# Set-up chunk reordered around the factor pipeline, and filler matmuls added to the last recurrent chunk

A Trainium2 kernel in raw Bass, reviewed for correctness before it was run.

## The reference

~~~python
import numpy as np
import jax
import jax.numpy as jnp
def _softmax(x, axis=-1):
    return jax.nn.softmax(x, axis=axis)
def _gelu(x):
    return jax.nn.gelu(x, approximate=True)
def _silu(x):
    return jax.nn.silu(x)
def _sigmoid(x):
    return jax.nn.sigmoid(x)
def _layernorm(x, axis=-1, eps=1e-05):
    m = jnp.mean(x, axis=axis, keepdims=True)
    v = jnp.var(x, axis=axis, keepdims=True)
    return (x - m) / jnp.sqrt(v + eps)
def _scatter_add(tgt, idx, src, axis=0):
    return tgt.at[idx].add(src)
def _segment_sum(src, seg, n):
    return jax.ops.segment_sum(src, seg, n)
kernel_name = 'mk_cond_resid_d2_seqx_r2_2d6c65'
def setup_inputs(seed: int=0):
    np.random.seed(seed)
    _w = jnp.asarray
    def _rec_inputs():
        import jax
        import jax.numpy as jnp
        _rk = jax.random.key(seed)
        x = -0.0003929 + 0.9999 * jax.random.normal(jax.random.fold_in(_rk, 1), (16, 512, 512), jnp.float32)
        _lenS = 512 - jax.random.randint(jax.random.fold_in(_rk, 7), (16,), 0, max(1, 512 // 4) + 1, jnp.int32)
        _lenS2 = 512 - jax.random.randint(jax.random.fold_in(_rk, 8), (16,), 0, max(1, 512 // 4) + 1, jnp.int32)
        cond_1024 = 0.00386106 + 1.00199 * jax.random.normal(jax.random.fold_in(_rk, 11), (16, 512), jnp.float32)
        return (x, cond_1024)
    x, cond_1024 = _rec_inputs()
    def _L0_cond_setup():
        import jax, jax.numpy as jnp
        import numpy as np
        RANK = 8
        LN_EPS = 1e-05
        key = jax.random.key(seed)
        ks = jax.random.split(key, 8)
        B, T, D = (16, 512, 512)
        A = 512
        I = 512
        OUT = D * RANK * 4
        s = 0.02
        return {'x': jax.random.normal(ks[0], (B, T, D), jnp.float32), 'ada_emb': jax.random.normal(ks[1], (B, A), jnp.float32), 'base_up': jax.random.normal(ks[2], (D, D), jnp.float32) * s, 'base_down': jax.random.normal(ks[3], (D, D), jnp.float32) * s, 'ln_gamma': jnp.ones((A,), jnp.float32), 'ln_beta': jnp.zeros((A,), jnp.float32), 'W1': jax.random.normal(ks[4], (A, I), jnp.float32) / np.sqrt(A), 'bias1': jnp.zeros((I,), jnp.float32), 'W2': jax.random.normal(ks[5], (I, OUT), jnp.float32) / np.sqrt(I), 'bias2': jnp.zeros((OUT,), jnp.float32)}
    _L0_cond_all = _L0_cond_setup()
    _L0_cond_in = {k: v for k, v in _L0_cond_all.items() if k in ('base_up', 'base_down', 'ln_gamma', 'ln_beta', 'W1', 'bias1', 'W2', 'bias2')}
    del _L0_cond_all
    def _L1_cond_setup():
        import jax, jax.numpy as jnp
        import numpy as np
        N, T, D, H = (128, 128, 512, 512)
        key = jax.random.key(seed)
        k1, k2, k3, k4 = jax.random.split(key, 4)
        x = jax.random.normal(k1, (N, T, D), dtype=jnp.float32)
        h0 = jax.random.normal(k2, (N, H), dtype=jnp.float32)
        Wx = jax.random.normal(k3, (D, H), dtype=jnp.float32) / jnp.sqrt(jnp.float32(D))
        Wh = jax.random.normal(k4, (H, H), dtype=jnp.float32) / jnp.sqrt(jnp.float32(H))
        b = jnp.zeros((H,), dtype=jnp.float32)
        return {'x': x, 'h0': h0, 'Wx': Wx, 'Wh': Wh, 'b': b}
    _L1_cond_all = _L1_cond_setup()
    _L1_cond_in = {k: v for k, v in _L1_cond_all.items() if k in ('Wx', 'Wh', 'b')}
    del _L1_cond_all
    return {'x': x, 'cond_1024': cond_1024, 'L0_cond_base_up': _L0_cond_in['base_up'], 'L0_cond_base_down': _L0_cond_in['base_down'], 'L0_cond_ln_gamma': _L0_cond_in['ln_gamma'], 'L0_cond_ln_beta': _L0_cond_in['ln_beta'], 'L0_cond_W1': _L0_cond_in['W1'], 'L0_cond_bias1': _L0_cond_in['bias1'], 'L0_cond_W2': _L0_cond_in['W2'], 'L0_cond_bias2': _L0_cond_in['bias2'], 'L1_cond_Wx': _L1_cond_in['Wx'], 'L1_cond_Wh': _L1_cond_in['Wh'], 'L1_cond_b': _L1_cond_in['b']}
def reference(x, cond_1024, L0_cond_base_up, L0_cond_base_down, L0_cond_ln_gamma, L0_cond_ln_beta, L0_cond_W1, L0_cond_bias1, L0_cond_W2, L0_cond_bias2, L1_cond_Wx, L1_cond_Wh, L1_cond_b):
    import jax
    import jax.numpy as jnp
    def _L0_cond_ref(x, ada_emb, base_up, base_down, ln_gamma, ln_beta, W1, bias1, W2, bias2):
        import jax, jax.numpy as jnp
        import numpy as np
        RANK = 8
        LN_EPS = 1e-05
        B, T, D = x.shape
        R = RANK
        mu = jnp.mean(ada_emb, axis=-1, keepdims=True)
        var = jnp.mean(jnp.square(ada_emb - mu), axis=-1, keepdims=True)
        c = (ada_emb - mu) / jnp.sqrt(var + LN_EPS) * ln_gamma + ln_beta
        h = jax.nn.gelu(c @ W1 + bias1, approximate=False)
        w = h @ W2 + bias2
        a1, b1, a2, b2 = [t.reshape(B, D, R) for t in jnp.split(w, 4, axis=-1)]
        u = jnp.einsum('btd,bdr->btr', x, a2)
        mid = jnp.einsum('btd,dl->btl', x, base_down) + jnp.einsum('btr,blr->btl', u, b2)
        mid = jax.nn.gelu(mid, approximate=False)
        v = jnp.einsum('blr,btl->btr', b1, mid)
        out = jnp.einsum('btl,kl->btk', mid, base_up) + jnp.einsum('bkr,btr->btk', a1, v)
        return x + out
    def _L1_cond_ref(x, h0, Wx, Wh, b):
        import jax, jax.numpy as jnp
        import numpy as np
        N, T, D, H = (128, 128, 512, 512)
        xW = jnp.einsum('ntd,dh->nth', x, Wx) + b
        def step(prev_h, xw_t):
            next_h = jnp.tanh(xw_t + prev_h @ Wh)
            return (next_h, next_h)
        _, hs = jax.lax.scan(step, h0, jnp.swapaxes(xW, 0, 1))
        return jnp.swapaxes(hs, 0, 1)
    x = x + _L0_cond_ref(x, cond_1024, L0_cond_base_up, L0_cond_base_down, L0_cond_ln_gamma, L0_cond_ln_beta, L0_cond_W1, L0_cond_bias1, L0_cond_W2, L0_cond_bias2)
    x = x + _L1_cond_ref(x, cond_1024, L1_cond_Wx, L1_cond_Wh, L1_cond_b)
    return x
_drawn_inputs = setup_inputs
def setup_inputs(seed=0):
    import zlib
    import numpy as np
    out = dict(_drawn_inputs(seed))
    spreads = {'L0_cond_ln_gamma': (1.0, 0.2),
     'L0_cond_ln_beta': (0.0, 0.1),
     'L0_cond_bias1': (0.0, 0.1),
     'L0_cond_bias2': (0.0, 0.1),
     'L1_cond_b': (0.0, 0.8)}
    factors = {'L0_cond_base_up': 3.8, 'L0_cond_base_down': 3.737, 'L1_cond_Wx': 8.0, 'L1_cond_Wh': 8.0}
    for name, (base, spread) in spreads.items():
        noise = np.random.default_rng([zlib.crc32(name.encode()), seed]).standard_normal(out[name].shape)
        drawn = base * np.exp(spread * noise) if base else spread * noise
        out[name] = jnp.asarray(drawn.astype(out[name].dtype))
    for name, factor in factors.items():
        out[name] = (out[name] * factor).astype(out[name].dtype)
    return out
~~~

## The kernel before

This version passed the check below.

~~~python
from contextlib import ExitStack
import concourse.bass as bass
from concourse import mybir
P = 128
F32 = mybir.dt.float32
F32R = mybir.dt.float32r
BF16 = mybir.dt.bfloat16
U32 = mybir.dt.uint32
ALU = mybir.AluOpType
ACT = mybir.ActivationFunctionType
AX = mybir.AxisListType
RANK = 8
LN_EPS = 1e-5
PARTS = 3
GROUPS = 2
REPS = 2
HI, LO = 0, 1
PASSES = ((HI, HI), (HI, LO), (LO, HI))
BULK_BANKS = 6
BANK_XT = (0, 1, 3, 4)
BANK_Y = (2, 5, 0, 1)
BANK_U = 2
BANK_MID = (3, 4, 5, 0)
BANK_V = 1
BANK_OUT = (2, 3, 4, 5)
BANK_XW = (0, 1, 2, 3)
def portions(costs, shares):
    total, out, i, at = sum(costs), [], 0, 0.0
    for n in range(len(shares)):
        first, end = i, total * sum(shares[:n + 1]) / sum(shares)
        while i < len(costs) and at + costs[i] / 2 <= end:
            at += costs[i]
            i += 1
        out.append((first, i if n < len(shares) - 1 else len(costs)))
    return out
def dense_items(kt, rank):
    main = [[(m, k, p) for k in range(kt) for p in range(len(PASSES))] for m in range(kt)]
    low = [[(m, g, -1 - w) for g in range(GROUPS) for w in (HI, LO)] for m in range(kt)]
    if rank:
        items = main[0] + main[1][:6] + low[0] + main[1][6:] + low[1]
    else:
        items = main[0][:9] + main[1][:9] + main[0][9:] + main[1][9:]
    for m in range(2, kt):
        items += main[m] + (low[m] if rank else [])
    return items
XT_SLOT = (0, 0, 1, 1)
Y_SLOT = (0, 1, 2, 2)
U_SLOT = (2, 3, 3, 4)
V_SLOT = (14, 14, 15, 15)
MID_SLOTS = (4, (0.5,) + (1,) * 9)
OUT_SLOTS = (16, (1,) * 9)
XW_SLOTS = (25, (1,) * 6 + (0.7,))
XLO_AT = (0, 0, 1, 2)
XALL_AT = (3, 7, 9, 11)
def build(nc: bass.Bass, x, cond, down, up, gamma, beta, w1, bias1, w2, bias2, wx, wh, b, y):
    B, T, D = x.shape
    KT = D // P
    TC = 512 // B
    NC = T // TC
    HT = KT // 2
    COLS = B * TC
    JB = P // TC
    JT = B // JB
    GB = B // GROUPS
    GC = GB * TC
    QUARTER = D * RANK
    W2C = P * RANK
    HALVES = 2 * 4 * KT
    assert COLS == 512 and GB * RANK * REPS == P and NC % 2 == 0 and KT == JT == 4 and TC == 32
    with ExitStack() as ctx:
        def sb(name, shape, dt=F32):
            return ctx.enter_context(nc.sbuf_tensor(name, shape, dt))
        def psum(name, shape, dt=F32):
            return ctx.enter_context(nc.psum_tensor(name, shape, dt))
        def sem(name):
            return ctx.enter_context(nc.semaphore(name))
        down_s = sb("down_s", [P, 2, KT, D], F32R)
        up_s = sb("up_s", [P, 2, KT, D], F32R)
        wx_s = sb("wx_s", [P, 2, KT, D], F32R)
        wh_s = sb("wh_s", [P, PARTS, KT, D], BF16)
        a2_s = sb("a2_s", [P, 2, KT, GROUPS, P], F32R)
        b1_s = sb("b1_s", [P, 2, KT, GROUPS, P], F32R)
        b2_s = sb("b2_s", [P, 2, GROUPS, D], F32R)
        a1_s = sb("a1_s", [P, 2, GROUPS, D], F32R)
        RING = 4
        work = sb("work", [P, RING + 2, KT * 512])
        x1 = work[:, 0:2, :].rearrange("p s (k n) -> p s k n", k=KT)
        xw = work[:, 2:4, :].rearrange("p s (k n) -> p s k n", k=KT)
        xn = work[:, 4, :].rearrange("p (j n) -> p j n", j=JT)
        yn = work[:, 5, :].rearrange("p (j n) -> p j n", j=JT)
        stage = sb("stage", [P, 2, KT, D])
        act_s = sb("act_s", [P, 2, KT, COLS], F32R)
        mid_s = sb("mid_s", [P, 2, KT, COLS], F32R)
        gel = sb("gel", [P, 2, COLS])
        rank = sb("rank", [P, COLS])
        rank_hi = sb("rank_hi", [P, COLS], F32R)
        rank_s = sb("rank_s", [P, COLS], F32R)
        mask = sb("mask", [P, COLS], U32)
        mask_b = sb("mask_b", [P, 2, GB])
        mask_i = sb("mask_i", [P, GB], U32)
        negsel = sb("negsel", [P, 1])
        ident = sb("ident", [P, P])
        z = sb("z", [P, KT, B])
        hf = sb("hf", [P, 4, KT, B])
        hs = sb("hs", [P, KT, PARTS, B], BF16)
        seen = sb("seen", [P, 1])
        hrem = sb("hrem", [P, KT, B])
        w2_s = (act_s, mid_s)
        w1_f = work[:, RING, :].rearrange("p (k n) -> p k n", k=KT)
        wrow = work[0:2 * B, 5, :].rearrange("b (s n) -> b s n", s=2)
        cn = work[0:B, 5, 0:2 * D].rearrange("b (s d) -> b s d", s=2)
        vecs = work[0:4 * KT, 5, 2 * D:2 * D + P]
        ln = sb("ln", [B, 8])
        cT = sb("cT", [P, KT, B])
        hT = sb("hT", [P, KT, B])
        h_s = sb("h_s", [P, KT, 2, B], F32R)
        fold = sb("fold", [2 * B, B])
        vT = sb("vT", [P, 4, KT])
        bias2T = sb("bias2T", [P, 4, KT, RANK])
        fac = sb("fac", [P, 2, GROUPS, REPS, GB, RANK])
        rec = psum("rec", [P, 2, 512])
        R = [rec[:, f, 0:HT * 4 * B].rearrange("p (m j b) -> p m j b", m=HT, j=4) for f in range(2)]
        bulk = psum("bulk", [P, BULK_BANKS, 512])
        cond_in = sem("cond_in")
        vec_in = sem("vec_in")
        vec_tr = sem("vec_tr")
        vT_done = sem("vT_done")
        small_in = sem("small_in")
        w1_in = sem("w1_in")
        stage_in = [sem(f"stage_in{i}") for i in range(2)]
        w2_in = [sem(f"w2_in{i}") for i in range(RING)]
        x_in = [sem(f"x_in{j}") for j in range(JT)]
        y_out = [sem(f"y_out{j}") for j in range(JT)]
        pool_set = sem("pool_set")
        chain = sem("chain")
        sqrt_done = sem("sqrt_done")
        cond_tr = sem("cond_tr")
        cT_done = sem("cT_done")
        hT_mm = sem("hT_mm")
        hT_done = sem("hT_done")
        up_tr = sem("up_tr")
        up_split = sem("up_split")
        w_hi = sem("w_hi")
        w_split = sem("w_split")
        fold_set = sem("fold_set")
        h_split = sem("h_split")
        w2_hi = sem("w2_hi")
        w2_lo = sem("w2_lo")
        row_hi = sem("row_hi")
        row_mm = sem("row_mm")
        row_done = sem("row_done")
        fac_mm = sem("fac_mm")
        fac_done = sem("fac_done")
        fac_tr = sem("fac_tr")
        fac_split = sem("fac_split")
        y_tr = sem("y_tr")
        x_tr = sem("x_tr")
        u_mm = sem("u_mm")
        mid_mm = sem("mid_mm")
        v_mm = sem("v_mm")
        out_mm = sem("out_mm")
        xw_mm = sem("xw_mm")
        rec_mm = sem("rec_mm")
        y_done = sem("y_done")
        xhi_done = sem("xhi_done")
        xlo_done = sem("xlo_done")
        rank_sel = sem("rank_sel")
        rank_rnd = sem("rank_rnd")
        rank_done = sem("rank_done")
        gel_done = sem("gel_done")
        mid_done = sem("mid_done")
        x_all = sem("x_all")
        x1_done = sem("x1_done")
        x1hi_done = sem("x1hi_done")
        x1lo_done = sem("x1lo_done")
        xw_done = sem("xw_done")
        z_done = sem("z_done")
        tanh_done = sem("tanh_done")
        rem_done = sem("rem_done")
        h_done = sem("h_done")
        xw_placed = sem("xw_placed")
        sum_done = sem("sum_done")
        w2_v = w2.rearrange("(k p) n -> p k n", p=P)
        W2_TILES = [(q, dt) for q in (2, 3, 1, 0) for dt in range(KT)]
        LAST = len(W2_TILES) - 1
        def turned(n):
            return rec[:, n % 2, 512 - GROUPS * P:512]
        def need(eng, s, n):
            if not isinstance(n, int) or n > 0:
                eng.wait_ge(s, n)
        def dma_x(eng, c, j):
            eng.dma_start(xn[:, j, :], x[j * JB:(j + 1) * JB, bass.ds(c * TC, TC), :]).then_inc(x_in[j], 16)
        block = ctx.enter_context(nc.Block())
        def plan(rank, first, shares):
            items = dense_items(KT, rank)
            parts = portions([1 if p >= 0 else 0.5 for _, _, p in items], shares)
            ends = {max(i for i, it in enumerate(items) if it[0] == m): m for m in range(KT)}
            starts = {min(i for i, it in enumerate(items) if it[0] == m): m for m in range(KT)}
            at = {m: first + next(n for n, (a, z) in enumerate(parts) if a <= i < z) for i, m in ends.items()}
            by_slot = {first + n: range(*part) for n, part in enumerate(parts)}
            return items, by_slot, starts, ends, at
        MID, OUT, XW = plan(True, *MID_SLOTS), plan(True, *OUT_SLOTS), plan(False, *XW_SLOTS)
        MID_AT, OUT_AT, XW_AT = MID[-1], OUT[-1], XW[-1]
        def tile_at(at, t):
            return [m for m in range(KT) if at[m] == t]
        def run_chunks(eng, chunk):
            chunk(-1, 0, recur=False, y_on=False)
            chunk(0, 0, y_on=False)
            with eng.Fori(0, (NC - 2) // 2) as i:
                chunk(i * 2 + 1, 1)
                chunk(i * 2 + 2, 0)
            chunk(NC - 1, 1, bulk_on=False)
            chunk(NC, 0, recur=False, bulk_on=False)
        @block.sync
        def _(sp):
            sp.dma_start(cn[:, 0, :], cond).then_inc(cond_in, 16)
            for v, vec in enumerate((gamma, beta, bias1, b)):
                sp.dma_start(vecs[v * KT:(v + 1) * KT, :], vec.rearrange("(k p) -> k p", p=P)).then_inc(vec_in, 16)
            for q in range(4):
                sp.dma_start(bias2T[:, q], bias2[q * QUARTER:(q + 1) * QUARTER].rearrange(
                    "(k p r) -> p k r", p=P, r=RANK)).then_inc(small_in, 16)
            sp.dma_start(w1_f, w1.rearrange("(k p) n -> p k n", p=P)).then_inc(w1_in, 16)
            def load_w2(n):
                q, dt = W2_TILES[n // 2]
                if n >= RING:
                    sp.wait_ge(w2_lo, n - RING + 1)
                c0 = q * QUARTER + dt * W2C + n % 2 * 512
                sp.dma_start(work[:, n % RING, :].rearrange("p (k n) -> p k n", k=KT),
                             w2_v[:, :, c0:c0 + 512]).then_inc(w2_in[n % RING], 16)
            def load_w(slot, w):
                sp.dma_start(stage[:, slot], w.rearrange("(k p) n -> p k n", p=P)).then_inc(stage_in[slot], 16)
            for n in range(RING):
                load_w2(n)
            load_w(1, up)
            for n in range(RING, RING + 2):
                load_w2(n)
            load_w(0, down)
            for n in range(RING + 2, HALVES - RING):
                load_w2(n)
            sp.wait_ge(hT_mm, 1)
            for j in range(JT):
                dma_x(sp, 0, j)
            for n in range(HALVES - RING, HALVES):
                load_w2(n)
            sp.wait_ge(w_split, 1)
            load_w(0, wx)
            sp.wait_ge(up_tr, KT)
            load_w(1, wh)
            def next_x(c):
                sp.wait_ge(x_tr, c * KT)
                for j in range(JT):
                    dma_x(sp, c, j)
            def store_y(c):
                for j in range(JT):
                    sp.wait_ge(y_done, c * JT + j + 1)
                    sp.dma_start(y[j * JB:(j + 1) * JB, bass.ds(c * TC, TC), :], yn[:, j, :]).then_inc(y_out[j], 16)
            next_x(1)
            next_x(2)
            with sp.Fori(0, NC - 3) as c:
                next_x(c + 3)
                store_y(c)
            for c in range(NC - 3, NC):
                store_y(c)
            for j in range(JT):
                sp.wait_ge(y_out[j], 16 * NC)
        @block.gpsimd
        def _(pool):
            nc.gpsimd.memset(ident[:], 0.0).then_inc(pool_set, 1)
            nc.gpsimd.memset(mask_b[:], 1.0).then_inc(pool_set, 1)
            pool.wait_ge(pool_set, 2)
            nc.gpsimd.affine_select(out=ident[:], in_=ident[:], compare_op=ALU.not_equal, fill=1.0, base=0,
                                    pattern=[[-1, P]], channel_multiplier=1).then_inc(pool_set, 1)
            for rep in range(REPS):
                m = mask_b[:, rep, :]
                base = -rep * GB * RANK
                nc.gpsimd.affine_select(out=m, in_=m, compare_op=ALU.is_ge, fill=0.0, base=base,
                                        pattern=[[-RANK, GB]], channel_multiplier=1).then_inc(pool_set, 1)
                pool.wait_ge(pool_set, 4 + 2 * rep)
                nc.gpsimd.affine_select(out=m, in_=m, compare_op=ALU.is_ge, fill=0.0, base=RANK - 1 - base,
                                        pattern=[[RANK, GB]], channel_multiplier=-1).then_inc(pool_set, 1)
            for n, dst in enumerate((down_s, wx_s)):
                pool.wait_ge(w_hi, n + 1)
                nc.gpsimd.tensor_tensor(dst[:, LO], stage[:, 0], dst[:, HI].bitcast(F32),
                                        ALU.subtract).then_inc(w_split, 1)
            pool.wait_ge(stage_in[1], 32)
            nc.gpsimd.tensor_copy(wh_s[:, 0], stage[:, 1]).then_inc(w_split, 1)
            pool.wait_ge(w_split, 3)
            nc.gpsimd.tensor_tensor(stage[:, 1], stage[:, 1], wh_s[:, 0], ALU.subtract).then_inc(w_split, 1)
            pool.wait_ge(w_split, 4)
            nc.gpsimd.tensor_copy(wh_s[:, 1], stage[:, 1]).then_inc(w_split, 1)
            pool.wait_ge(w_split, 5)
            nc.gpsimd.tensor_tensor(wh_s[:, 2], stage[:, 1], wh_s[:, 1], ALU.subtract).then_inc(w_split, 1)
            def chunk(c, par, recur=True, bulk_on=True, y_on=True):
                if not recur:
                    return
                for t in range(TC):
                    n = c * TC + t
                    if t == 0:
                        need(pool, x1lo_done, (c + 1) * KT)
                    pool.wait_ge(tanh_done, 2 * n + 2)
                    xs = x1[:, par].rearrange("p k (b t) -> p k b t", t=TC)[:, :, :, t]
                    nc.gpsimd.tensor_tensor(xs, xs, hf[:, t % 4], ALU.add).then_inc(sum_done, 1)
            run_chunks(pool, chunk)
        @block.scalar
        def _(act):
            act.wait_ge(chain, 5)
            nc.scalar.activation(ln[:, 4:5], ln[:, 3:4], ACT.Sqrt).then_inc(sqrt_done, 1)
            def w2_high(n):
                act.wait_ge(w2_in[n % RING], 16 * (n // RING + 1))
                if n >= 2:
                    act.wait_ge(row_hi, n - 1)
                    act.wait_ge(w2_lo, n - 1)
                nc.scalar.copy(w2_s[n % 2][:, HI].rearrange("p k n -> p (k n)"), work[:, n % RING, :]).then_inc(w2_hi, 1)
            w2_high(0)
            w2_high(1)
            act.wait_ge(hT_mm, 1)
            act.wait_ge(vT_done, 1)
            for m in range(KT):
                h1 = bulk[:, 1, m * B:(m + 1) * B]
                nc.scalar.activation(hT[:, m, :], h1, ACT.Gelu, bias=vT[:, 2, m:m + 1])
                last = nc.scalar.activation(h_s[:, m, HI, :], h1, ACT.Gelu, bias=vT[:, 2, m:m + 1])
            last.then_inc(hT_done, 1)
            for n in range(HALVES):
                if n + 2 < HALVES:
                    w2_high(n + 2)
                act.wait_ge(row_mm, n + 1)
                if n >= 4:
                    act.wait_ge(fac_mm, n // 2 - 1)
                nc.scalar.copy(wrow[:, n // 2 % 2, n % 2 * 512:n % 2 * 512 + 512],
                               bulk[0:2 * B, 2 + n % 2, :]).then_inc(row_done, 1)
                if n == RING + 2:
                    act.wait_ge(stage_in[0], 16)
                    nc.scalar.copy(down_s[:, HI], stage[:, 0]).then_inc(w_hi, 1)
            def place(par, t, f):
                nc.scalar.activation(R[f][:, :, 3, :],
                                     xw[:, par].rearrange("p k (b t) -> p k b t", t=TC)[:, f * HT:(f + 1) * HT, :, t],
                                     ACT.Copy).then_inc(xw_placed, 1)
            def chunk(c, par, recur=True, bulk_on=True, y_on=True):
                nxt, np_ = c + 1, 1 - par if recur else par
                for t in range(TC):
                    for f in range(2) if recur else ():
                        n = c * TC + t
                        half = slice(f * HT, (f + 1) * HT)
                        act.wait_ge(z_done, 2 * n + f + 1)
                        nc.scalar.activation(hs[:, half, 0, :], z[:, half], ACT.Tanh)
                        if f == 0 and not (isinstance(n, int) and n < 4):
                            act.wait_ge(sum_done, n - 3)
                        nc.scalar.activation(hf[:, t % 4, half], z[:, half], ACT.Tanh).then_inc(tanh_done, 1)
                    for f in range(2) if recur and t + 1 < TC else ():
                        if t == 0 and f == 1:
                            act.wait_ge(xw_done, (c + 1) * KT)
                        place(par, t + 1, f)
                    for k in tile_at(XT_SLOT, t) if bulk_on else ():
                        act.wait_ge(x_tr, nxt * KT + k + 1)
                        if k == 0:
                            need(act, xw_mm, nxt * KT)
                        nc.scalar.copy(act_s[:, HI, k], bulk[:, BANK_XT[k], :]).then_inc(xhi_done, 1)
                    for j in tile_at(Y_SLOT, t - 1) if y_on else ():
                        act.wait_ge(y_tr, (c - 1) * JT + j + 1)
                        nc.scalar.copy(yn[:, j, :], bulk[:, BANK_Y[j], :]).then_inc(y_done, 1)
                    if y_on and recur and t == TC - 1:
                        for j in range(JT):
                            act.wait_ge(y_out[j], 16 * c)
                    if not bulk_on:
                        continue
                    if not recur and t == U_SLOT[-1]:
                        act.wait_ge(stage_in[0], 32)
                        nc.scalar.copy(wx_s[:, HI], stage[:, 0]).then_inc(w_hi, 1)
                    for m in tile_at(MID_AT, t):
                        act.wait_ge(mid_mm, nxt * KT + m + 1)
                        need(act, mid_done, nxt * KT + m - 1)
                        if m == 0:
                            need(act, out_mm, nxt * KT)
                        nc.scalar.activation(gel[:, m % 2], bulk[:, BANK_MID[m], :], ACT.Gelu)
                        nc.scalar.activation(mid_s[:, HI, m], bulk[:, BANK_MID[m], :],
                                             ACT.Gelu).then_inc(gel_done, 1)
                    for m in tile_at(OUT_AT, t - 1):
                        act.wait_ge(x1_done, nxt * KT + m + 1)
                        nc.scalar.copy(act_s[:, HI, m], x1[:, np_, m]).then_inc(x1hi_done, 1)
                    for m in tile_at(XW_AT, t):
                        if m == KT - 1:
                            continue
                        act.wait_ge(xw_mm, nxt * KT + m + 1)
                        nc.scalar.activation(xw[:, np_, m], bulk[:, BANK_XW[m], :], ACT.Identity,
                                             bias=vT[:, 3, m:m + 1]).then_inc(xw_done, 1)
                if bulk_on:
                    if recur:
                        act.wait_ge(z_done, 2 * TC * (c + 1) - 1)
                    act.wait_ge(xw_done, nxt * KT + KT - 1)
                    place(np_, 0, 0)
                    if recur:
                        act.wait_ge(z_done, 2 * TC * (c + 1))
                    m = KT - 1
                    nc.scalar.activation(R[1][:, 0:HT - 1, 3, :], xw[:, np_].rearrange(
                        "p k (b t) -> p k b t", t=TC)[:, HT:m, :, 0], ACT.Copy)
                    act.wait_ge(xw_mm, nxt * KT + KT)
                    nc.scalar.activation(R[1][:, HT - 1, 3, :], bulk[:, BANK_XW[m], :].rearrange(
                        "p (b t) -> p b t", t=TC)[:, :, 0], ACT.Identity, bias=vT[:, 3, m:m + 1]).then_inc(xw_placed, 1)
                    nc.scalar.activation(xw[:, np_, m], bulk[:, BANK_XW[m], :], ACT.Identity,
                                         bias=vT[:, 3, m:m + 1]).then_inc(xw_done, 1)
            run_chunks(act, chunk)
        @block.vector
        def _(dve):
            links = [0]
            def link(ins):
                links[0] += 1
                ins.then_inc(chain, 1)
                dve.wait_ge(chain, links[0])
            dve.wait_ge(cond_in, 16)
            link(nc.vector.tensor_reduce(ln[:, 0:1], cn[:, 0, :], AX.X, ALU.add))
            link(nc.vector.tensor_scalar(ln[:, 1:2], ln[:, 0:1], 1.0 / D, None, ALU.mult))
            link(nc.vector.tensor_scalar(cn[:, 1, :], cn[:, 0, :], ln[:, 1:2], None, ALU.subtract))
            link(nc.vector.tensor_tensor_reduce(out=gel[0:B, 0, :], in0=cn[:, 1, :], in1=cn[:, 1, :], scale=1.0,
                                                scalar=0.0, op0=ALU.mult, op1=ALU.add, accum_out=ln[:, 2:3]))
            link(nc.vector.tensor_scalar(ln[:, 3:4], ln[:, 2:3], 1.0 / D, LN_EPS, ALU.mult, ALU.add))
            dve.wait_ge(sqrt_done, 1)
            link(nc.vector.reciprocal(ln[:, 5:6], ln[:, 4:5]))
            link(nc.vector.tensor_scalar(ln[:, 6:7], ln[:, 5:6], ln[:, 5:6], ln[:, 3:4], ALU.mult, ALU.mult))
            link(nc.vector.tensor_scalar(ln[:, 7:8], ln[:, 6:7], -0.5, 1.5, ALU.mult, ALU.add))
            link(nc.vector.tensor_scalar(ln[:, 6:7], ln[:, 7:8], ln[:, 5:6], None, ALU.mult))
            link(nc.vector.tensor_scalar(cn[:, 1, :], cn[:, 1, :], ln[:, 6:7], None, ALU.mult))
            dve.wait_ge(vec_tr, 1)
            nc.vector.tensor_copy(vT[:], bulk[:, 2, 0:4 * KT].rearrange("p (v k) -> p v k", v=4)).then_inc(vT_done, 1)
            dve.wait_ge(cond_tr, 1)
            dve.wait_ge(vT_done, 1)
            dve.wait_ge(small_in, 64)
            for k in range(KT):
                last = nc.vector.tensor_scalar(cT[:, k, :], bulk[:, 0, k * B:(k + 1) * B], vT[:, 0, k:k + 1],
                                               vT[:, 1, k:k + 1], ALU.mult, ALU.add)
            last.then_inc(cT_done, 1)
            h0 = bulk[:, 0, KT * B:2 * KT * B].rearrange("p (k b) -> p k b", k=KT)
            link(nc.vector.tensor_copy(hs[:, :, 0, :], h0))
            link(nc.vector.tensor_tensor(hrem[:], h0, hs[:, :, 0, :], ALU.subtract))
            link(nc.vector.tensor_copy(hs[:, :, 1, :], hrem[:]))
            nc.vector.tensor_tensor(hs[:, :, 2, :], hrem[:], hs[:, :, 1, :], ALU.subtract)
            nc.vector.memset(negsel[0:P // 2, :], 0.0)
            nc.vector.memset(negsel[P // 2:P, :], -1.0)
            nc.vector.memset(rank[:], 0.0)
            dve.wait_ge(pool_set, 7)
            nc.vector.tensor_tensor(fold[:], ident[0:2 * B, 0:B], ident[0:2 * B, B:2 * B], ALU.add).then_inc(fold_set, 1)
            link(nc.vector.tensor_tensor(mask_i[:], mask_b[:, 0, :], mask_b[:, 1, :], ALU.add))
            mv = mask[:].rearrange("p (g b t) -> p g b t", g=GROUPS, t=TC)
            for g in range(GROUPS):
                last = nc.vector.tensor_copy(mv[:, g], mask_i[:].rearrange("p (b o) -> p b o", o=1)
                                             .broadcast_to([P, GB, TC]))
            link(last)
            def w2_low(n):
                dve.wait_ge(w2_hi, n + 1)
                if n >= 2:
                    dve.wait_ge(row_mm, n - 1)
                dst = w2_s[n % 2].rearrange("p s k n -> p s (k n)")
                nc.vector.tensor_tensor(dst[:, LO], work[:, n % RING, :], dst[:, HI].bitcast(F32),
                                        ALU.subtract).then_inc(w2_lo, 1)
            def split_up(k):
                dve.wait_ge(up_tr, k + 1)
                src = bulk[:, 4 + k % 2, :]
                link(nc.vector.tensor_copy(up_s[:, HI, k], src))
                nc.vector.tensor_tensor(up_s[:, LO, k], src, up_s[:, HI, k].bitcast(F32),
                                        ALU.subtract).then_inc(up_split, 1)
            def factor(n):
                q, dt = W2_TILES[n]
                f = fac[:, n % 2]
                dve.wait_ge(fac_mm, n + 1)
                if n >= 2:
                    dve.wait_ge(fac_split, n - 1)
                pw = rec[:, n % 2, 0:RANK * B].rearrange("p (r g b) -> p g b r", r=RANK, g=GROUPS)
                bias = bias2T[:, q, dt:dt + 1, :].broadcast_to([P, GB, RANK])
                for rep in range(REPS):
                    for g in range(GROUPS):
                        last = nc.vector.tensor_tensor(f[:, g, rep], pw[:, g], bias, ALU.add)
                last.then_inc(fac_done, 1)
            def split_factor(n):
                q, dt = W2_TILES[n]
                if q in (1, 2):
                    dst = (b1_s if q == 1 else a2_s)[:, :, dt].rearrange("p s g n -> p s (g n)")
                    src = fac[:, n % 2].rearrange("p g e b r -> p (g e b r)")
                    dve.wait_ge(fac_done, n + 1)
                else:
                    dst = (a1_s if q == 0 else b2_s)[:, :, :, dt * P:(dt + 1) * P]
                    src = turned(n).rearrange("p (g n) -> p g n", g=GROUPS)
                    dve.wait_ge(fac_tr, (n % 8) - 3 if n < 8 else (n - 12) + 5)
                link(nc.vector.tensor_copy(dst[:, HI], src))
                nc.vector.tensor_tensor(dst[:, LO], src, dst[:, HI].bitcast(F32), ALU.subtract).then_inc(fac_split, 1)
            w2_low(0)
            dve.wait_ge(hT_done, 1)
            nc.vector.tensor_tensor(h_s[:, :, LO, :], hT[:], h_s[:, :, HI, :].bitcast(F32),
                                    ALU.subtract).then_inc(h_split, 1)
            for n in range(1, HALVES):
                w2_low(n)
                if RING < n <= RING + KT:
                    split_up(n - RING - 1)
                if n >= 4 and n % 2 == 0:
                    factor(n // 2 - 2)
                if n >= 5 and n % 2:
                    split_factor(n // 2 - 2)
            def chunk(c, par, recur=True, bulk_on=True, y_on=True):
                nxt, np_ = c + 1, 1 - par if recur else par
                for t in range(TC):
                    if recur:
                        n = c * TC + t
                        for f in range(2):
                            dve.wait_ge(rec_mm, 2 * n + f + 1)
                            nc.vector.tensor_reduce(z[:, f * HT:(f + 1) * HT], R[f].rearrange("p m j b -> p m b j"),
                                                    AX.X, ALU.add).then_inc(z_done, 1)
                        for f in range(2):
                            half = slice(f * HT, (f + 1) * HT)
                            dve.wait_ge(tanh_done, 2 * n + f + 1)
                            nc.vector.tensor_tensor(hs[:, half, 1, :], hf[:, t % 4, half], hs[:, half, 0, :],
                                                    ALU.subtract)
                            nc.vector.tensor_tensor(hrem[:, half], hf[:, t % 4, half], hs[:, half, 0, :],
                                                    ALU.subtract).then_inc(rem_done, 1)
                            dve.wait_ge(rem_done, 2 * n + f + 1)
                            nc.vector.tensor_tensor(hs[:, half, 2, :], hrem[:, half], hs[:, half, 1, :],
                                                    ALU.subtract).then_inc(h_done, 1)
                    if not bulk_on:
                        continue
                    if not recur and t == 0:
                        factor(LAST - 1)
                    for k in tile_at(XLO_AT, t):
                        dve.wait_ge(xhi_done, nxt * KT + k + 1)
                        nc.vector.tensor_tensor(act_s[:, LO, k], bulk[:, BANK_XT[k], :],
                                                act_s[:, HI, k].bitcast(F32), ALU.subtract).then_inc(xlo_done, 1)
                    if not recur and t == 1:
                        split_factor(LAST - 1)
                        factor(LAST)
                    if not recur and t == 2:
                        split_factor(LAST)
                    for e, last_slot, mm, bank in ((0, U_SLOT[-1], u_mm, BANK_U), (1, V_SLOT[-1], v_mm, BANK_V)):
                        if t == last_slot:
                            dve.wait_ge(mm, nxt + 1)
                            nc.vector.tensor_copy(seen[:], bulk[:, bank, 0:1])
                            nc.vector.copy_predicated(rank[:], mask[:], bulk[:, bank, :]).then_inc(rank_sel, 1)
                        if t == last_slot + 1:
                            dve.wait_ge(rank_sel, 2 * nxt + e + 1)
                            nc.vector.tensor_copy(rank_hi[:], rank[:]).then_inc(rank_rnd, 1)
                            dve.wait_ge(rank_rnd, 2 * nxt + e + 1)
                            if e == 0:
                                need(dve, out_mm, nxt * KT)
                            else:
                                dve.wait_ge(mid_mm, (nxt + 1) * KT)
                            nc.vector.scalar_tensor_tensor(out=rank_s[:], in0=rank_hi[:].bitcast(F32),
                                                           scalar=negsel[:, 0:1], in1=rank[:], op0=ALU.mult,
                                                           op1=ALU.add).then_inc(rank_done, 1)
                    for k in tile_at(XALL_AT, t):
                        if k == 0:
                            need(dve, y_tr, c * JT)
                        dve.wait_ge(xlo_done, nxt * KT + k + 1)
                        nc.vector.tensor_tensor(x1[:, np_, k], act_s[:, HI, k].bitcast(F32),
                                                act_s[:, LO, k].bitcast(F32), ALU.add).then_inc(x_all, 1)
                    for m in tile_at(MID_AT, t - 1):
                        dve.wait_ge(gel_done, nxt * KT + m + 1)
                        nc.vector.tensor_tensor(mid_s[:, LO, m], gel[:, m % 2], mid_s[:, HI, m].bitcast(F32),
                                                ALU.subtract).then_inc(mid_done, 1)
                    for m in tile_at(OUT_AT, t):
                        dve.wait_ge(out_mm, nxt * KT + m + 1)
                        dve.wait_ge(x_all, nxt * KT + m + 1)
                        nc.vector.scalar_tensor_tensor(out=x1[:, np_, m], in0=x1[:, np_, m], scalar=2.0,
                                                       in1=bulk[:, BANK_OUT[m], :], op0=ALU.mult,
                                                       op1=ALU.add).then_inc(x1_done, 1)
                    for m in tile_at(OUT_AT, t - 1):
                        dve.wait_ge(x1hi_done, nxt * KT + m + 1)
                        nc.vector.tensor_tensor(act_s[:, LO, m], x1[:, np_, m], act_s[:, HI, m].bitcast(F32),
                                                ALU.subtract).then_inc(x1lo_done, 1)
            run_chunks(dve, chunk)
        @block.tensor
        def _(pe):
            pe.wait_ge(pool_set, 3)
            pe.wait_ge(vec_in, 64)
            nc.tensor.transpose(bulk[:, 2, 0:4 * KT], vecs, ident[0:4 * KT, 0:4 * KT]).then_inc(vec_tr, 1)
            pe.wait_ge(chain, 10)
            for k in range(KT):
                nc.tensor.transpose(bulk[:, 0, k * B:(k + 1) * B], cn[:, 1, k * P:(k + 1) * P], ident[0:B, 0:B])
            for k in range(KT):
                last = nc.tensor.transpose(bulk[:, 0, (KT + k) * B:(KT + k + 1) * B], cn[:, 0, k * P:(k + 1) * P],
                                           ident[0:B, 0:B])
            last.then_inc(cond_tr, 1)
            pe.wait_ge(cT_done, 1)
            pe.wait_ge(w1_in, 16)
            for m in range(KT):
                for k in range(KT):
                    last = nc.tensor.matmul(bulk[:, 1, m * B:(m + 1) * B], w1_f[:, k, m * P:(m + 1) * P], cT[:, k, :],
                                            start=(k == 0), stop=(k == KT - 1))
            last.then_inc(hT_mm, 1)
            def turn_up(k):
                if k == 0:
                    pe.wait_ge(stage_in[1], 16)
                if k >= 2:
                    pe.wait_ge(up_split, k - 1)
                for n in range(KT):
                    last = nc.tensor.transpose(bulk[:, 4 + k % 2, n * P:(n + 1) * P],
                                               stage[:, 1, n, k * P:(k + 1) * P], ident[:])
                last.then_inc(up_tr, 1)
            def turn(n):
                pe.wait_ge(fac_done, n + 1)
                for g in range(GROUPS):
                    last = nc.tensor.transpose(turned(n)[:, g * P:(g + 1) * P],
                                               fac[:, n % 2, g].rearrange("p e b r -> p (e b r)"), ident[:])
                last.then_inc(fac_tr, 1)
            def spread(n):
                pe.wait_ge(row_done, 2 * n + 2)
                if n >= 2:
                    pe.wait_ge(fac_split, n - 1)
                wv = wrow[:, n % 2, :].rearrange("b (d r) -> b d r", r=RANK)
                for r in range(RANK):
                    last = nc.tensor.matmul(rec[:, n % 2, r * B:(r + 1) * B], wv[:, :, r], fold[:],
                                            start=True, stop=True)
                last.then_inc(fac_mm, 1)
            pe.wait_ge(fold_set, 1)
            pe.wait_ge(h_split, 1)
            for n in range(HALVES):
                for part, ready, done in ((HI, w2_hi, row_hi), (LO, w2_lo, row_mm)):
                    pe.wait_ge(ready, n + 1)
                    if part == HI and n >= 2:
                        pe.wait_ge(row_done, n - 1)
                    for k in range(KT):
                        last = nc.tensor.matmul(bulk[0:2 * B, 2 + n % 2, :], h_s[:, k].rearrange("p s b -> p (s b)"),
                                                w2_s[n % 2][:, part, k, :], start=(part == HI and k == 0),
                                                stop=(part == LO and k == KT - 1))
                    last.then_inc(done, 1)
                if n >= 3 and n % 2:
                    spread(n // 2 - 1)
                if n >= 4 and n % 2 == 0 and W2_TILES[n // 2 - 2][0] in (0, 3):
                    turn(n // 2 - 2)
                if RING <= n < RING + KT:
                    turn_up(n - RING)
            pe.wait_ge(w_split, 1)
            def rank_in(out_bank, fac_s, src, k):
                for g in range(GROUPS):
                    for p, (a, w) in enumerate(PASSES):
                        last = nc.tensor.matmul(bulk[:, out_bank, g * GC:(g + 1) * GC], fac_s[:, w, k, g, :],
                                                src[:, a, k, g * GC:(g + 1) * GC], start=(k == g == p == 0),
                                                stop=(k == KT - 1 and p == len(PASSES) - 1), skip_group_check=True)
                return last
            def dense(stage_plan, i, banks, w_s, src, rank_f, done):
                items, _, starts, ends, _ = stage_plan
                m, k, p = items[i]
                if p >= 0:
                    a, w = PASSES[p]
                    mm = nc.tensor.matmul(bulk[:, banks[m], :], w_s[:, w, k, m * P:(m + 1) * P], src[:, a, k, :],
                                          start=(i in starts), stop=(i in ends), skip_group_check=True)
                else:
                    mm = nc.tensor.matmul(bulk[:, banks[m], k * GC:(k + 1) * GC],
                                          rank_f[:, -1 - p, k, m * P:(m + 1) * P], rank_s[:, k * GC:(k + 1) * GC],
                                          start=False, stop=(i in ends), skip_group_check=True)
                if i in ends:
                    mm.then_inc(done, 1)
            def quadrant(fo, fi):
                for m in range(HT):
                    for k in range(fi * HT, (fi + 1) * HT):
                        for q in range(PARTS):
                            n = fo * HT + m
                            last = nc.tensor.matmul(R[fo][:, m, 0:PARTS, :], wh_s[:, q, k, n * P:(n + 1) * P],
                                                    hs[:, k, :, :], start=(m == k == q == 0),
                                                    stop=(k == KT - 1 and q == PARTS - 1), skip_group_check=True)
                return last
            def chunk(c, par, recur=True, bulk_on=True, y_on=True):
                nxt, np_ = c + 1, 1 - par if recur else par
                if recur and not y_on:
                    pe.wait_ge(w_split, 6)
                for t in range(TC):
                    if recur:
                        n = c * TC + t
                        need(pe, h_done, 2 * n - 1)
                        pe.wait_ge(xw_placed, 2 * n + 1)
                        quadrant(0, 0)
                        pe.wait_ge(xw_placed, 2 * n + 2)
                        quadrant(1, 0)
                        need(pe, h_done, 2 * n)
                        quadrant(0, 1).then_inc(rec_mm, 1)
                        quadrant(1, 1).then_inc(rec_mm, 1)
                    for k in tile_at(XT_SLOT, t) if bulk_on else ():
                        if k == 0:
                            need(pe, xw_done, nxt * KT - 2)
                        if k == 2:
                            need(pe, xw_done, nxt * KT)
                        for j in range(JT):
                            if k == 0:
                                pe.wait_ge(x_in[j], 16 * (nxt + 1))
                            last = nc.tensor.transpose(bulk[:, BANK_XT[k], j * P:(j + 1) * P],
                                                       xn[:, j, k * P:(k + 1) * P], ident[:])
                        last.then_inc(x_tr, 1)
                    if not recur and bulk_on:
                        if t == 0:
                            spread(LAST)
                        elif t == 1:
                            turn(LAST - 1)
                    for j in tile_at(Y_SLOT, t) if y_on else ():
                        if j == 0:
                            pe.wait_ge(sum_done, c * TC)
                            if recur:
                                pe.wait_ge(xw_done, c * KT + 3)
                        if j >= 2 and bulk_on:
                            pe.wait_ge(xlo_done, nxt * KT + j - 1)
                        for k in range(KT):
                            last = nc.tensor.transpose(bulk[:, BANK_Y[j], k * P:(k + 1) * P],
                                                       x1[:, 1 - par, k, j * P:(j + 1) * P], ident[:])
                        last.then_inc(y_tr, 1)
                    if not bulk_on:
                        continue
                    for k in tile_at(U_SLOT, t):
                        if k == 0 and y_on:
                            pe.wait_ge(y_done, (c - 1) * JT + 1)
                        pe.wait_ge(xlo_done, nxt * KT + k + 1)
                        last = rank_in(BANK_U, a2_s, act_s, k)
                        if k == KT - 1:
                            last.then_inc(u_mm, 1)
                    if not recur and t == 2:
                        turn(LAST)
                    for i in MID[1].get(t, ()):
                        m, _, p = MID[0][i]
                        if i in MID[2] and m in (2, 3) and y_on:
                            pe.wait_ge(y_done, (c - 1) * JT + m)
                        if p == -1 and m == 0:
                            pe.wait_ge(rank_done, 2 * nxt + 1)
                        dense(MID, i, BANK_MID, down_s, act_s, b2_s, mid_mm)
                    for k in tile_at(V_SLOT, t):
                        if k == 0 and y_on:
                            pe.wait_ge(y_done, c * JT)
                        pe.wait_ge(mid_done, nxt * KT + k + 1)
                        last = rank_in(BANK_V, b1_s, mid_s, k)
                        if k == KT - 1:
                            last.then_inc(v_mm, 1)
                    for i in OUT[1].get(t, ()):
                        m, _, p = OUT[0][i]
                        if i == 0:
                            pe.wait_ge(rank_sel, 2 * nxt + 1)
                            if not recur:
                                pe.wait_ge(fac_split, LAST + 1)
                        if p == -1 and m == 0:
                            pe.wait_ge(rank_done, 2 * nxt + 2)
                        dense(OUT, i, BANK_OUT, up_s, mid_s, a1_s, out_mm)
                    for i in XW[1].get(t, ()):
                        m, k, p = XW[0][i]
                        if i == 0 and not recur:
                            pe.wait_ge(w_split, 2)
                        if i in XW[2] and m == 1:
                            pe.wait_ge(rank_sel, 2 * nxt + 2)
                        if p == 0 and m == 0:
                            pe.wait_ge(x1lo_done, nxt * KT + k + 1)
                        dense(XW, i, BANK_XW, wx_s, act_s, None, xw_mm)
            run_chunks(pe, chunk)
_INS = ["x", "cond_1024", "L0_cond_base_down", "L0_cond_base_up", "L0_cond_ln_gamma", "L0_cond_ln_beta", "L0_cond_W1",
        "L0_cond_bias1", "L0_cond_W2", "L0_cond_bias2", "L1_cond_Wx", "L1_cond_Wh", "L1_cond_b"]
def kernel(**inputs):
    import numpy as _np
    import concourse.bacc as _bacc
    from concourse import mybir as _mybir
    from concourse.bass_utils import run_bass_kernel_spmd as _run
    nc = _bacc.Bacc("TRN2", target_bir_lowering=False, num_devices=1)
    arrays, args = {}, []
    for name in _INS:
        a = _np.ascontiguousarray(inputs[name])
        arrays[f"in_{name}_dram"] = a
        args.append(nc.dram_tensor(f"in_{name}_dram", a.shape, _mybir.dt.from_np(a.dtype), kind="ExternalInput").ap())
    out = nc.dram_tensor("out_0_dram", inputs["x"].shape, _mybir.dt.float32, kind="ExternalOutput").ap()
    build(nc, *args, out)
    r = _run(nc, [arrays], core_ids=[0])
    return r.results[0]["out_0_dram"]
~~~

## The change

The last recurrent chunk has no dense work for the TensorEngine, so `IDLE_MM` throwaway matmuls per time step fill its idle gaps and keep its clock from dropping. They write a bank of `bulk` whose contents are no longer needed and use operands already resident in SBUF. In the first chunk, which has no recurrence, the `wx` rounding and the last two factor tiles move to later slots. The `x` splits, the `u` product and the first dense tile then start without queueing behind them.

~~~diff
--- before.py
+++ after.py
@@ -16,8 +16,9 @@
 REPS = 2
 HI, LO = 0, 1
 PASSES = ((HI, HI), (HI, LO), (LO, HI))
 BULK_BANKS = 6
+IDLE_MM = 5
 BANK_XT = (0, 1, 3, 4)
 BANK_Y = (2, 5, 0, 1)
 BANK_U = 2
 BANK_MID = (3, 4, 5, 0)
@@ -362,9 +363,9 @@
                         for j in range(JT):
                             act.wait_ge(y_out[j], 16 * c)
                     if not bulk_on:
                         continue
-                    if not recur and t == U_SLOT[-1]:
+                    if not recur and t == MID_AT[0] - 1:
                         act.wait_ge(stage_in[0], 32)
                         nc.scalar.copy(wx_s[:, HI], stage[:, 0]).then_inc(w_hi, 1)
                     for m in tile_at(MID_AT, t):
                         act.wait_ge(mid_mm, nxt * KT + m + 1)
@@ -513,18 +514,18 @@
                             nc.vector.tensor_tensor(hs[:, half, 2, :], hrem[:, half], hs[:, half, 1, :],
                                                     ALU.subtract).then_inc(h_done, 1)
                     if not bulk_on:
                         continue
-                    if not recur and t == 0:
-                        factor(LAST - 1)
                     for k in tile_at(XLO_AT, t):
                         dve.wait_ge(xhi_done, nxt * KT + k + 1)
                         nc.vector.tensor_tensor(act_s[:, LO, k], bulk[:, BANK_XT[k], :],
                                                 act_s[:, HI, k].bitcast(F32), ALU.subtract).then_inc(xlo_done, 1)
-                    if not recur and t == 1:
+                    if not recur and t == 0:
+                        factor(LAST - 1)
+                    if not recur and t == U_SLOT[-1] - 1:
                         split_factor(LAST - 1)
                         factor(LAST)
-                    if not recur and t == 2:
+                    if not recur and t == U_SLOT[-1] + 1:
                         split_factor(LAST)
                     for e, last_slot, mm, bank in ((0, U_SLOT[-1], u_mm, BANK_U), (1, V_SLOT[-1], v_mm, BANK_V)):
                         if t == last_slot:
                             dve.wait_ge(mm, nxt + 1)
@@ -694,8 +695,12 @@
                         for k in range(KT):
                             last = nc.tensor.transpose(bulk[:, BANK_Y[j], k * P:(k + 1) * P],
                                                        x1[:, 1 - par, k, j * P:(j + 1) * P], ident[:])
                         last.then_inc(y_tr, 1)
+                    if recur and not bulk_on:
+                        for k in range(IDLE_MM):
+                            nc.tensor.matmul(bulk[:, BANK_U + 1, :], down_s[:, HI, 0, 0:P], act_s[:, HI, k % KT, :],
+                                             start=True, stop=True)
                     if not bulk_on:
                         continue
                     for k in tile_at(U_SLOT, t):
                         if k == 0 and y_on:
@@ -703,9 +708,9 @@
                         pe.wait_ge(xlo_done, nxt * KT + k + 1)
                         last = rank_in(BANK_U, a2_s, act_s, k)
                         if k == KT - 1:
                             last.then_inc(u_mm, 1)
-                    if not recur and t == 2:
+                    if not recur and t == U_SLOT[-1] + 1:
                         turn(LAST)
                     for i in MID[1].get(t, ()):
                         m, _, p = MID[0][i]
                         if i in MID[2] and m in (2, 3) and y_on:
~~~

## The check

The check is the build for the chip, then a run in the instruction-level simulator with its race detector on. The run must end, and the outputs must be finite and agree with the reference within bounds. The ways it can end:

A. it passes
B. a data race: two accesses to the same memory (SBUF, PSUM or DRAM) that nothing orders, a PSUM bank conflict among them
C. a semaphore race: a wait that different increments can meet, or an increment or clear that is not ordered with a wait and can change what the wait sees
D. deadlock or hang: instructions wait on each other for ever, whether the build finds the cycle, the simulator stops, or the run times out
E. NaN or inf turns up in an output or on the way
F. wrong values: finite, but they differ from the reference by more than the check allows
G. a read of memory that was never written or still holds another tile's data, or an access out of bounds
H. the build refuses the kernel: no space, an operand or instruction that the hardware rules do not allow, or a check of the builder such as low-precision accumulation
I. the chip stops the program with an error

## The review, before the run

**Moved set-up work (chunk −1), deadlock**

- `LAST` is 15. Set-up leaves `spread(14)`, `factor(13)` and `split_factor(13)` done, so `fac_mm` is 15 and `fac_split` is 14.
- PE at t=0 does the XT transposes 0 and 1, then `spread(15)`, which needs `fac_split` 14 and `row_done` 32. Both are met.
- DVE at t=0 now does XLO 0 and 1 before `factor(14)`. XLO needs `xhi_done`, which needs `x_tr` from PE work placed before `spread(15)`. There is no cycle.
- PE `turn(14)` at t=1 needs `fac_done` 15 from DVE t=0.
- DVE at t=3 runs `split_factor(14)`, needing `fac_tr` 7 from that turn, then `factor(15)`, needing `fac_mm` 16 from PE t=0.
- PE `turn(15)` at t=5 needs `fac_done` 16 from DVE t=3. It precedes the MID items of that slot.
- DVE `split_factor(15)` at t=5 needs `fac_tr` 8. `rank_done` 1 comes after it, and PE first asks for that at slot 7.
- The `u_mm` wait on DVE at t=4 needs only U work that PE issues by t=4.
- `a1_s` is still guarded by `pe.wait_ge(fac_split, LAST + 1)` at slot 16.

**`rec` and `fac` reuse**

Tile 14 uses bank and slot 0; tile 15 uses 1. Each turn waits for its factor, and each split waits for its turn. This is safe.

**`wx` copy**

The MID costs total 56 over 9.5 shares, so tile 0 ends in slot 7 and the copy runs at t=6. `w_hi` still counts 1 then 2. The consumer waits `w_split` 2 at slot 25. This is safe.

**`act_s` as the former `w2_s[0]`**

ACT has waited `row_mm` 32 before writing HI, and DVE's LO follows `xhi_done`. Moving `factor(14)` later removes no guard.

**Filler matmuls: operands and shape**

- `recur and not bulk_on` holds only for chunk NC−1 = 15.
- `down_s` is constant by then. `act_s[:, HI]` was last written as `x1hi`, and PE waited `x1lo_done` after it. Nobody writes it again.
- The output is 512 fp32 columns, one bank, with matching float32r operands. Every XW group is closed. Nothing reads the result, so values are unaffected.

**Filler matmuls: the bank (least trusted place)**

`BANK_U + 1` is bank 3, and `BANK_XW[3]` is also 3. At the end of chunk 14, ACT makes two reads of bank 3:

1. The placement into `R[1][:, HT - 1, 3, :]`, which increments `xw_placed` to 2 + 15·64 = 962.
2. `nc.scalar.activation(xw[:, np_, m], bulk[:, BANK_XW[m], :], ...)`, which increments `xw_done` to 16·4 = 64.

The PE waits before the first filler group (c=15, t=0, n=480) are:

- `xw_placed` 2n+2 = 962. This is the first read only; the second follows it in ACT order.
- `h_done` 960 and `sum_done` 480. These descend from the tanh of step 479, which ACT issues before both reads.
- `pe.wait_ge(xw_done, c * KT + 3)` = 63. This covers xw tiles 0 to 2. It was sized for `BANK_Y[0]` = 2 and stops one increment short of the bank 3 read.

In ordinary chunks, bank 3 is reused only after `if k == 2: need(pe, xw_done, nxt * KT)`. That line sits in the XT path, which `bulk_on=False` skips. So at t=0, five TensorE writes to all of bank 3 have no order against ACT's full-bank read.

From t=1 the order exists: ACT waits `xw_done` (c+1)·KT = 64 before `place(par, 1, 1)`, and PE waits for that placement.

In elapsed time, 36 recurrent matmuls and four transposes probably separate the two accesses, so the numbers would likely survive. That spacing is not a semaphore edge. The Trainium skill's PSUM page asks for a semaphore between engines per bank and quadrant, and this pair has none. The existing code adds explicit waits even for accesses many slots apart, which fits a checker that judges by ordering.

**Numerics**

Arithmetic is unchanged; only order moves.

A 15%, B 77%, C 2%, D 2%, E 1%, F 1%, G 1%, H 1%, I 0%.

Forecast: B.

## The result

The version failed with a data race.

~~~text
PsumBankConflict: PSUM bank conflict (core 0): PE WRITE(bulk) and the earlier Activation READ(bulk) both use PSUM bank 5, partitions 0-31, and nothing orders them: the earlier instruction is Activation instruction #3349 and engine PE is only synchronized with Activation instructions through #3348. Two engines may not access one 2048-byte PSUM bank within the same 32-partition quadrant at the same time, reads included and whether or not their bytes overlap (here partitions 0-127 on Activation and 0-127 on PE): the bank is one single-ported RAM per partition and the hardware does not arbitrate. On trn2 the NEFF runs to completion and NRT reports TRAINIUM_NC_ERROR_TYPE_PSUM_COLLISION (NRT_EXEC_COMPLETED_WITH_ERR, code 1004), a colliding read can return corrupted data and a colliding Activation or DVE write is mostly dropped; measured for every pairing of a PE write, an Activation read or write and a DVE read or write in one block, clean across quadrants and across banks. Order the two with a semaphore wait, or put them on different banks. (neuron-cc's scheduler fences such pairs, in a pass concourse does not run; Tile serializes the accesses to each PSUM bank.)
Prior Instruction I-2823 : ACT Activation out=[dt.float32@work_set+7680:[[12288, 128], [1, 512]]] in=[dt.float32@bulk_set+1536:[[3072, 128], [1, 512]], dt.float32@vT_set+15:[[16, 128], [1, 1]], 1, 0] func=ActivationFunctionType.Identity  update:S[xw_done]++1
Current Instruction I-13503 :  PE Matmult out=[dt.float32@bulk_set+1536:[[3072, 128], [1, 512]]] in=[dt.float32r@act_s_set:[[4096, 128], [1, 512]], dt.float32r@down_s_set:[[4096, 128], [1, 128]]] start_tensor_calc=True stop_tensor_calc=True tile_size=(128, 128) tile_position=(0, 0) 
~~~

## The repair

A later version passed the same check. Against the failing version:

~~~diff
--- before.py
+++ after.py
@@ -698,7 +698,7 @@
                         last.then_inc(y_tr, 1)
                     if recur and not bulk_on:
                         for k in range(IDLE_MM):
-                            nc.tensor.matmul(bulk[:, BANK_U + 1, :], down_s[:, HI, 0, 0:P], act_s[:, HI, k % KT, :],
+                            nc.tensor.matmul(bulk[:, BANK_XT[KT - 1], :], down_s[:, HI, 0, 0:P], act_s[:, HI, k % KT, :],
                                              start=True, stop=True)
                     if not bulk_on:
                         continue
~~~

## Why

**The fault**

The filler matmuls write `bulk[:, BANK_U + 1, :]`. `BANK_U` is 2, so this is index 3 of `bulk`. `rec` takes two banks before `bulk`, so index 3 is the message's PSUM bank 5. The offset agrees: `bulk_set+1536` is 3 · 512.

`BANK_XW[3]` is also 3. At the end of a chunk with bulk work, ACT reads that bank twice in this order:

1. The placement into `R[1][:, HT - 1, 3, :]`, with `.then_inc(xw_placed, 1)`.
2. The copy of all 512 columns into `xw[:, np_, m]`, with `.then_inc(xw_done, 1)`.

The message's earlier instruction is the second read:

- Its bias `vT_set+15` is `vT[:, 3, 3]`.
- Its output `work_set+7680` is 4096 + 2048 + 1536, that is `xw[:, 1, 3]`.
- Chunk 14 (`i` = 6 in `chunk(i * 2 + 2, 0)`) has `np_` = 1 and is the last one with bulk work.

`recur and not bulk_on` holds only for chunk NC−1 = 15. Before its first fillers (t = 0, n = 480) PE has these waits:

- `pe.wait_ge(xw_placed, 2 * n + 2)` asks for 962. Increment 962 belongs to the first read.
- `pe.wait_ge(xw_done, c * KT + 3)` asks for 63. The second read makes increment 64.
- `h_done` 960 and `sum_done` 480 go back to the tanh of step 479, which ACT issues before both reads.

PE is therefore ordered after the placement and not after the next ACT instruction. This matches the message: the read is #3349 and PE "is only synchronized with Activation instructions through #3348".

In recurrent chunks with bulk work, PE's first write to index 3 is the transpose for k = 2, behind `need(pe, xw_done, nxt * KT)`. Chunk 15 skips that transpose and its wait. The fillers thus became the bank's next writer with no guard.

From t = 1 the order exists. At t = 0 ACT waits for `xw_done` 64 before placing `xw` for the next step's second half, and PE waits for that placement.

**The repair**

The repair changes only the filler's bank, to `BANK_XT[KT - 1]`, which is index 4. That index appears in `BANK_XT`, `BANK_MID` and `BANK_OUT`, but not in `BANK_XW` or `BANK_Y`.

Its last access before the fillers is DVE's read of `bulk[:, BANK_OUT[m], :]` for m = 2 in chunk 14. The same engine later makes `x1lo_done` for that tile. PE waited for `x1lo_done` up to 64 in the XW work of chunk 14, before any filler. Nothing reads index 4 afterwards, because the final stores use indices 2, 5, 0 and 1.

The unordered pair no longer shares a bank, so this is a cure and does not merely quiet the check. The version with it passed.

The moved `factor`, `split_factor`, `turn` and `wx` copy are unchanged between the failing and the passing version. They have nothing to do with the failure.

**What is not settled**

Keeping index 3 and adding `pe.wait_ge(xw_done, (c + 1) * KT)` before the fillers should also order the pair (not run). No run shows whether the two accesses overlap in time, or whether the fillers speed anything up.

## On a chip

It could do harm: the Trainium skill's PSUM page says a TensorE write and a ScalarE read of one bank and quadrant at the same time raise `PSUM_COLLISION`, and that colliding reads mostly return wrong data; here that read feeds `xw` for the last recurrent chunk. Whether the two would meet in time is not shown, since 36 recurrent matmuls and four transposes lie between PE's wait for `xw_placed` 962 and the first filler, and that distance is no guarantee.

## The review in hindsight

The review named the fault and the right letter. The deciding step was to evaluate `BANK_U + 1` as 3, find the same number in `BANK_XW`, and then compare increments with waits: 962 for the placement and 64 for the full copy, against PE's waits for 962 and 63. It also saw why the ordinary chunks are safe: the `if k == 2: need(pe, xw_done, nxt * KT)` wait goes away with `bulk_on=False`. The tool's #3349 against #3348 is the same one-instruction gap.

The review kept elapsed time apart from order: it expected the values to survive and still forecast a race. Its closing of the moved set-up work also held, since those lines stayed in the version that passed. No real flaw shows.

## What to carry to other kernels

When filler or warm-up work writes a PSUM bank thought to be free, look up every table and index that resolves to that bank, and find its last read or write on each other engine. Then check that the writer waits for that access's own increment or for one ordered after it; a wait met by the instruction just before it leaves the bank unordered. In a tail iteration that skips stages, list the waits skipped with them, because they may have been the only guard on a reused bank.
